# A change to a kernel

A Trainium2 kernel in raw Bass. Each change is traced through the code before it is run; then its result is given, and at the end why.

## The kernel

This version passes the check below. Parts that the changes do not touch are left out, as marked.

~~~python
from contextlib import ExitStack
import numpy as np
import concourse.bass as bass
from concourse import mybir
FP32 = mybir.dt.float32
FP32R = mybir.dt.float32r
BF16 = mybir.dt.bfloat16
I32 = mybir.dt.int32
U32 = mybir.dt.uint32
ALU = mybir.AluOpType
ACT = mybir.ActivationFunctionType
B, T, DM = 8, 128, 512
P = 128
KC = DM // P
E, R0 = 8, 16
R1, R3 = 32, 16
HQ, HK, D = 32, 8, 128
REP = HQ // HK
PAGES, PSIZE, NPP = 64, 32, 16
L = NPP * PSIZE
NK = L + T
KT = NK // P
KCT = L // P
N_IT = HK * B
EPS = 1e-6
LANG_BIAS, SCALING0, SCALING1, SCALING3 = 5.0, 2.0, 0.5, 2.0
MASKED = -1e30
# ... lines 28 to 36 stand in the diff
C3 = float(np.float32(TWO_PI - C1 - C2))
ROUND = float(1.5 * 2**23)
PI_BELOW = float(np.float32(3.1415925))
def ge(eng, sem, value):
    if isinstance(value, int) and value <= 0:
        return
    eng.wait_ge(sem, value)
def wait_apart(eng, sem, value, passed):
    eng.wait_ge(sem, value)
    if not isinstance(value, int):
        eng.sem_inc(passed, 1)
def matmul3(pe, out, lhs, rhs, start, stop):
    pe.matmul(out, lhs[0], rhs[0], start=start, stop=False)
    pe.matmul(out, lhs[0], rhs[1], start=False, stop=False)
    return pe.matmul(out, lhs[1], rhs[0], start=False, stop=stop)
def f32(ap):
    return ap.bitcast(FP32)
def build(nc, x, xT, W, a1, b1, a3, b3, bcat0, bias3, kv_cache, table, q_w, k_w, inv_freq, ids, out):
    ctx = ExitStack()
    with ctx:
        def sb(name, shape, dt=FP32):
            return ctx.enter_context(nc.sbuf_tensor(name, shape, dt))
        def sem(name):
            return ctx.enter_context(nc.semaphore(name))
        resid = sb("resid", [P, B, DM])
        xTr = sb("xTr", [P, B, KC, T])
        WH = sb("WH", [P, 2 * WG], FP32R)
        WL = sb("WL", [P, 2 * WG], FP32R)
        Wraw = sb("Wraw", [P, WPIECE])
        ident = sb("ident", [P, P])
        tabs = sb("tabs", [P, B, 4, D])
        mask_all = sb("mask_all", [P, B, L], BF16)
        mask = sb("mask", [P, NK], BF16)
        adapters = sb("adapters", [P, B * KC * R1])
        adapter_rows = sb("adapter_rows", [P, 2 * B + 1], U32)
        select = sb("select", [P, 2, B])
        chosen = sb("chosen", [P, 2])
        key_rows = sb("key_rows", [P, N_IT * KCT], U32)
        rows = sb("rows", [P, KCT], U32)
        biasb = sb("biasb", [P, DM])
        neg_half = sb("neg_half", [P, 8])
        XH = sb("XH", [P, KC, T], FP32R)
        XL = sb("XL", [P, KC, T], FP32R)
        KV = sb("KV", [P, KT, 2 * D])
        VH = sb("VH", [P, KT, D], FP32R)
        VL = sb("VL", [P, KT, D], FP32R)
        KTH = sb("KTH", [P, NK], FP32R)
        KTL = sb("KTL", [P, NK], FP32R)
        QTH = sb("QTH", [P, REP * T], FP32R)
        QTL = sb("QTL", [P, REP * T], FP32R)
        rt1 = sb("rt1", [P, (REP + 1) * D])
        rt2 = sb("rt2", [P, (REP + 1) * D])
        roped = sb("roped", [P, (REP + 1) * D])
        knew = sb("knew", [P, D])
        S = sb("S", [P, REP, NK])
        PH = sb("PH", [P, 3, REP * T], FP32R)
        PL = sb("PL", [P, 3, REP * T], FP32R)
        OH = sb("OH", [P, REP * T], FP32R)
        OL = sb("OL", [P, REP * T], FP32R)
# ... lines 96 to 103 left out
        SP = [ctx.enter_context(nc.psum_tensor(f"SP{i}", [P, 1024], FP32)) for i in range(2)]
        PP = [ctx.enter_context(nc.psum_tensor(f"PP{i}", [P, 512], FP32)) for i in range(2)]
        MA = ctx.enter_context(nc.psum_tensor("MA", [P, 512], FP32))
        MB = ctx.enter_context(nc.psum_tensor("MB", [P, 512], FP32))
        def wcol(piece):
            return ((piece + NPIECE) % (2 * NPIECE)) * WPIECE
        passed = sem("passed")
        def piece_col(i):
            return ((i + 2 * NPIECE) % (2 * NPIECE)) * WPIECE
        def split(eng, hi, lo, src, hi_done, count):
            eng.tensor_scalar(hi, src, 1.0, 1.0, ALU.mult, ALU.mult).then_inc(hi_done, 1)
            wait_apart(eng, hi_done, count, passed)
            return eng.tensor_tensor(lo, src, f32(hi), ALU.subtract)
# ... lines 117 to 393 stand in the diff
        nc.gpsimd.indirect_dma_start(v["adapters"][:, b * n:(b + 1) * n], None, a_rows, bass.IndirectOffsetOnAxis(
            ap=v["adapter_rows"][:, layer * B + b:layer * B + b + 1], axis=0)).then_inc(loaded, 16)
    if layer:
        nc.gpsimd.indirect_dma_start(v["adapters"][:, B * n:B * n + DM], None, v["b3"], bass.IndirectOffsetOnAxis(
            ap=v["adapter_rows"][:, 2 * B:2 * B + 1], axis=0)).then_inc(loaded, 16)
def over_batches(eng, body):
    half = B // 2
    body(0, 0, 0)
    body(1, 1, half)
    with eng.Fori(1, half - 1) as m:
        body(2 * m, 0, m)
        body(2 * m + 1, 1, m + half)
    body(B - 2, 0, half - 1)
# ... lines 407 to 412 stand in the diff
    SP, PP, MT = v["SP"], v["PP"], (v["MA"], v["MB"])
    kv = v["KV"][:, :, :].rearrange("p a b -> p (a b)")
    S = v["S"]
    select = v["select"][:, layer, :]
    groups = B * rank // P
    n = KC * rank
# ... lines 419 to 421 left out
    Braw = v["adapters"][:, B * n:B * n + DM] if layer else kv[:, 0:DM]
    flat = lambda t: v[t][:, :, :].rearrange("p a b -> p (a b)")[:, 0:KC * P]
    hi_lo = [(v["QTH"][:, :], v["QTL"][:, :]), (flat("VH"), flat("VL"))][0:groups]
    A = [[t.rearrange("p (c r) -> p c r", c=KC) for t in pair] for pair in hi_lo]
    A4 = [[t.rearrange("p (c b r) -> p c b r", c=KC, b=per) for t in pair] for pair in hi_lo]
    BH, BL = v["PH"][:, 0, :], v["PL"][:, 0, :]
    X = [[t[:, :, :].rearrange("p c t -> p (c t)") for t in (XH, XL)], [v[t][:, 0:DM] for t in ("KTH", "KTL")]]
    xs = [S[:, u, 0:DM] for u in range(2)]
    y = [S[:, 2 + u, 0:DM] for u in range(2)]
# ... lines 431 to 439 stand in the diff
    def row(b):
        return resid[:, bass.ds(b, 1), :].rearrange("p a d -> p (a d)")
# ... lines 442 to 468 stand in the diff
                if exists(k - 2):
                    ge(act, xT_done, k - 1)
                    ge(act, y_done, k - 1)
                act.activation(xs[u], row(b), ACT.Copy).then_inc(x_copied, 1)
            def high_xT(k, u):
                act.wait_ge(xT_done, k + 1)
                ge(act, base_done, k - 1)
                act.activation(X[u][0], MT[u][:, :], ACT.Copy).then_inc(xT_high, 1)
            def high_low(k, u):
# ... lines 478 to 480 left out
                act.activation(low[u][0], PP[u][:, 0:T], ACT.Copy, scale=chosen[:, u:u + 1]).then_inc(low_high, 1)
            def keep_yT(k, u, b):
                act.wait_ge(yT_done, k + 1)
                act.activation(xTr[:, bass.ds(b, 1), :, :].rearrange("p a c t -> p (a c t)"), SP[u][:, DM:2 * DM],
                               ACT.Copy).then_inc(yT_kept, 1)
            def step(k, u, b):
                high_low(k, u)
# ... lines 488 to 496 stand in the diff
            for g in range(groups):
                act.activation(A4[g][0], Araw[g], ACT.Copy).then_inc(ab_high, 1)
            high_xT(0, 0)
            if not last_layer:
                act.wait_ge(b_loaded, 16 * per)
            act.activation(BH, Braw, ACT.Copy).then_inc(ab_high, 1)
# ... lines 503 to 506 left out
        def _(dve):
            def choose(k, u, b):
                dve.tensor_copy(chosen[:, u:u + 1], select[:, bass.ds(b, 1)]).then_inc(chosen_done, 1)
# ... lines 510 to 516 left out
            def add(k, u):
                dve.wait_ge(base_done, k + 1)
                if last_layer:
                    dve.wait_ge(x_biased, k + 1)
                    ge(dve, stored[u], 16 * (k // 2))
                else:
                    ge(dve, y_kept, k - 1)
                    ge(dve, yT_done, k - 1)
                    dve.wait_ge(x_copied, k + 1)
                dve.tensor_tensor(y[u], SP[u][:, 0:DM], xo[u] if last_layer else xs[u], ALU.add).then_inc(y_done, 1)
# ... lines 527 to 533 stand in the diff
            for g in range(groups):
                dve.wait_ge(ab_high, g + 1)
                dve.tensor_tensor(A4[g][1], Araw[g], f32(A4[g][0]), ALU.subtract).then_inc(ab_split, 1)
            low_xT(0, 0)
            dve.wait_ge(ab_high, groups + 1)
            dve.tensor_tensor(BL, Braw, f32(BH), ALU.subtract).then_inc(ab_split, 1)
            over_batches(dve, step)
        @block.tensor
        def _(pe):
# ... lines 543 to 554 left out
            def x_of(u, c):
                return X[u][0][:, c * T:(c + 1) * T], X[u][1][:, c * T:(c + 1) * T]
# ... lines 557 to 564 left out
            def times_w(k, u, chunks):
                if chunks[0] == 0:
                    ge(pe, y_done, k - 1)
                for c in chunks:
                    at = wbase + c * DM
                    matmul3(pe, SP[u][:, 0:DM], x_of(u, c), (WH[:, at:at + DM], WL[:, at:at + DM]), c == 0, False)
            def times_b(k, u):
                pe.wait_ge(low_split, k + 1)
                if isinstance(k, int) and k == 0:
                    pe.wait_ge(ab_split, groups + 1)
                matmul3(pe, SP[u][:, 0:DM], low[u], (BH, BL), False, True).then_inc(base_done, 1)
            def step(k, u, b):
                times_a(k, u)
                times_w(k, u, range(KC // 2))
                if exists(k + 1):
                    transpose_x(k + 1, 1 - u)
                times_w(k, u, range(KC // 2, KC))
                if not last_layer and exists(k - 1):
                    transpose_y(k - 1, 1 - u)
                times_b(k, u)
# ... lines 585 to 588 left out
def attention(nc, sem, v):
    (resid, xTr, XH, XL, WH, WL, Wraw, ident, tabs, mask_all, mask, KV, key_rows, rows, VH, VL, KTH, KTL, QTH, QTL, rt1, rt2,
     roped, knew, S, PH, PL, OH, OL, squares, ssq, var, rstd, mx, nbias, rsum, rinv, SP, PP, MA, MB,
     neg_half) = (v[k] for k in (
         "resid xTr XH XL WH WL Wraw ident tabs mask_all mask KV key_rows rows VH VL KTH KTL QTH QTL rt1 rt2 "
         "roped knew S PH PL OH OL squares ssq var rstd mx nbias rsum rinv SP PP MA MB neg_half").split())
    kv_cache, W = v["kv_cache"], v["W"]
# ... lines 596 to 610 left out
    with nc.Block() as block:
        @block.sync
        def _(sp):
            def load_piece(i):
                p = i + NPIECE
                sp.dma_start(Wraw[:, :], W[bass.ds(p // NPIECE, 1), :, bass.ds((p % NPIECE) * WPIECE, WPIECE)]
                             .rearrange("g p n -> p (g n)")).then_inc(w_loaded, 16)
# ... lines 618 to 748 left out
        def _(dve):
# ... lines 750 to 753 left out
            def rope_mults(j, at, n, src, table, read):
                wide = [P, n, D]
                x3 = src.rearrange("p (h d) -> p h d", h=n)
                for k, t in enumerate((rt1, rt2)):
                    last = dve.tensor_tensor(t[:, at:at + n * D].rearrange("p (h d) -> p h d", h=n), x3,
# ... lines 759 to 982 left out
def kernel(**inputs):
    import concourse.bacc as bacc
    from concourse.bass_utils import run_bass_kernel_spmd
    a = {k: np.asarray(x) for k, x in inputs.items()}
    def chunks(w):
# ... lines 988 to 994 stand in the diff
    W[HK + 1, :, W_BASE3:] = chunks(a["L3_cond_W"]).reshape(P, -1)
    for g in range(HK):
        rows = slice(g * REP * D, (g + 1) * REP * D)
        kv = np.concatenate([a["L2_cond_Wk"][g * D:(g + 1) * D], a["L2_cond_Wv"][g * D:(g + 1) * D]], 0)
        W[g + 1, :, W_Q:W_KV] = chunks(a["L2_cond_Wq"][rows]).reshape(P, -1)
# ... lines 1000 to 1029 left out
~~~

## The check

Each version is built for the chip and then run in the instruction-level simulator with its race detector on. The run must end, and the outputs must be finite and agree with the reference within bounds. A version can fail by a data race, a semaphore race, a deadlock, NaN or inf, wrong values, a read of memory that it has not written, or a refusal by the build. The simulator fills memory that was never written with NaN and refuses most reads of bytes that still belong to an earlier tile.

## Change 1, to the kernel above

~~~diff
--- before.py
+++ after.py
@@ -28,9 +28,9 @@
 WG = 5120
 NPIECE = 8
 WPIECE = WG // NPIECE
+AR = E * R0 + E
 W_Q, W_KV, W_O = 0, KC * REP * D, KC * (REP * D + 2 * D)
-W_BASE0, W_AR, W_BASE1, W_BASE3 = 0, KC * DM, W_O, W_O
-AR = E * R0 + E
+W_AR, W_BASE0, W_BASE1, W_BASE3 = 0, KC * AR, W_O, W_O
 TWO_PI = 2 * np.pi
 C1 = 6.28125
 C2 = float(np.float32(int((TWO_PI - C1) * 2.0**21) / 2.0**21))
@@ -117,277 +117,313 @@
         def low_part(lo, hi, src):
             return nc.gpsimd.tensor_tensor(lo, src, f32(hi), ALU.subtract)
         adapters1_in, adapters3_in = sem("adapters1_in"), sem("adapters3_in")
-        setup(nc, sem, locals())
         layer0(nc, sem, locals())
         lora_layer(nc, sem, locals(), "l1", 0, R1, W_BASE1 + WG, adapters1_in, 16 * B, None)
         attention(nc, sem, locals())
         lora_layer(nc, sem, locals(), "l3", 1, R3, W_BASE3, adapters3_in, 16 * (B + 1), out)
-def setup(nc, sem, v):
-    ident, tabs, mask_all, mask, neg_half, WH, WL, Wraw = (
-        v[k] for k in ("ident", "tabs", "mask_all", "mask", "neg_half", "WH", "WL", "Wraw"))
-    ang, turns, red = (v["S"][:, i, 0:B * D // 2].rearrange("p (b f) -> p b f", b=B) for i in range(3))
-    cosv = v["S"][:, 3, 0:B * D // 2].rearrange("p (b f) -> p b f", b=B)
-    sinv = v["rt2"][:, 0:B * D // 2].rearrange("p (b f) -> p b f", b=B)
-    redc = v["roped"][:, 0:B * D // 2].rearrange("p (b f) -> p b f", b=B)
-    keyno = v["rt1"][:, 0:L]
-    invf = v["knew"][:, 0:D // 2]
-    qw, kw = v["rt1"][:, 512:640], v["KV"][:, 0, 0:D]
-    seqi = v["KV"][:, 1, 0:B].bitcast(I32)
-    seqf, pos, tokno, key_in_page = (v["KV"][:, 2, 16 * i:16 * i + B] for i in range(4))
-    adapter_i = v["KV"][:, 1, 32:32 + 2 * B].bitcast(I32)
-    adapter_f, picked = v["KV"][:, 1, 64:64 + 2 * B], v["KV"][:, 1, 96:96 + B]
-    slot, batch_in_4 = (v["KV"][:, 1, 112 + 16 * i:112 + 16 * i + n] for i, n in ((0, 2), (1, B)))
-    b_row, batch_no = v["KV"][:, 1, 144:145], v["KV"][:, 1, 160:160 + B]
-    pages_i = v["KV"][:, 3, 0:B * KCT].bitcast(I32)
-    pages, first_rows = (v["KV"][:, 4, 32 * i:32 * i + B * KCT] for i in range(2))
-    loaded, w_loaded, const, w_high, w_low, step, sin_done, cos_done, tok_in, pages_in, rows_found = (
-        sem(f"setup_{n}") for n in ("loaded", "w_loaded", "const", "w_high", "w_low", "step", "sin", "cos", "tok", "pages", "rows"))
-    ids = v["ids"]
-    n_ids = 2 * B
+def layer0(nc, sem, v):
+    ident, tabs, mask_all, mask, neg_half, WH, WL, Wraw, resid, xTr, XH, XL, KV, S, select = (v[k] for k in (
+        "ident tabs mask_all mask neg_half WH WL Wraw resid xTr XH XL KV S select").split())
+    SP, PP, MT, rt1, rt2, roped, knew = v["SP"], v["PP"], (v["MA"], v["MB"]), v["rt1"], v["rt2"], v["roped"], v["knew"]
+    NH = E * R0
+    flat_tabs = tabs[:, :, :, :].rearrange("p b n d -> p (b n d)")
+    third = (KC * AR + KC * DM) // 2
+    ends = [0, third, 2 * third, 3 * third, 3 * third + WPIECE, WG]
+    part_raw = [flat_tabs[:, 0:third], flat_tabs[:, third:2 * third], flat_tabs[:, 2 * third:3 * third], Wraw[:, :],
+                v["adapters"][:, 0:ends[5] - ends[4]]]
+    w = WG
+    part_hi_lo = [(WH[:, w + ends[i]:w + ends[i + 1]], WL[:, w + ends[i]:w + ends[i + 1]]) for i in range(5)]
+    def pairs(t):
+        return t.rearrange("p (b f) -> p b f", b=B)
+    N2 = B * D // 2
+    ang, turns, red, cosv = (pairs(S[:, i, 0:N2]) for i in range(4))
+    Braw = S[:, :, N2:N2 + P]
+    sinv, redc = pairs(rt2[:, 0:N2]), pairs(roped[:, 0:N2])
+    keyno = rt1[:, 0:L]
+    invf = knew[:, 0:D // 2]
+    qw, kw = rt1[:, 512:640], KV[:, 0, 0:D]
+    ids_i, ids_f = KV[:, 1, 0:4 * B].bitcast(I32), KV[:, 1, 32:32 + 4 * B]
+    adapter_f, seqf, lang = ids_f[:, 0:2 * B], ids_f[:, 2 * B:3 * B], ids_f[:, 3 * B:4 * B]
+    picked, slot, b_row, batch_in_side, batch_no = (
+        KV[:, 1, 64 + 16 * i:64 + 16 * i + n] for i, n in enumerate((B, 2, 1, B, B)))
+    pos, tokno, key_in_page = (KV[:, 2, 16 * i:16 * i + B] for i in range(3))
+    pages_i = KV[:, 3, 0:B * KCT].bitcast(I32)
+    pages, first_rows = (KV[:, 4, 32 * i:32 * i + B * KCT] for i in range(2))
+    enum, lang_bias = rt2[:, 512:512 + B * E], roped[:, 512:512 + B * E]
+    all8 = lambda t: t.rearrange("p (b e) -> p b e", b=B)
+    small = [[KV[:, 0, 128 + 64 * u + 8 * i:136 + 64 * u + 8 * i] for i in range(8)] for u in range(2)]
+    diff, ediff, esum, w0, w1 = ([KV[:, 2, 128 + 8 * u + i:129 + 8 * u + i] for u in range(2)] for i in range(5))
+    hg = [KV[:, 3 + u, 128:128 + NH] for u in range(2)]
+    X = [[t[:, :, :].rearrange("p c t -> p (c t)") for t in (XH, XL)], [v[t][:, 0:DM] for t in ("KTH", "KTL")]]
+    H = [(v["OH"][:, u * NH:(u + 1) * NH], v["OL"][:, u * NH:(u + 1) * NH]) for u in range(2)]
+    BH, BL = v["PH"][:, 0, :], v["PL"][:, 0, :]
+    names = ("const ids_in invf_in norms_in x0T_in xT_in x_in pages_in b_in zeros part_high part_split rest_split b_high b_split "
+             "trig angles sines misc rows_found x_high x_split routed base logits top place diff exp index w0 w1 g gated hT "
+             "hT_high hT_split lora added").split()
+    (const, ids_in, invf_in, norms_in, x0T_in, xT_in, x_in, pages_in, b_in, zeros, part_high, part_split, rest_split, b_high,
+     b_split, trig, angles, sines, misc, rows_found, x_high, x_split, routed, base_done, logits_done, top_done, place_done,
+     diff_done, exp_done, index_done, w0_done, w1_done, g_done, gated, hT_done, hT_high, hT_split, lora_done, added) = (
+         sem(f"l0_{n}") for n in names)
+    part_in = [sem(f"l0_part{i}_in") for i in range(5)]
+    N_CONST = 5 + P // PSIZE
+    exists = step_exists
+    def batch(t, b):
+        return t[:, bass.ds(b, 1), :].rearrange("p a d -> p (a d)")
+    def batch_xT(b):
+        return xTr[:, bass.ds(b, 1), :, :].rearrange("p a c t -> p (a c t)")
     with nc.Block() as block:
         @block.sync
         def _(sp):
+            sp.dma_start(ids_i, v["ids"].partition_broadcast(P)).then_inc(ids_in, 16)
+            for i in range(5):
+                sp.dma_start(part_raw[i], v["W"][0, :, ends[i]:ends[i + 1]]).then_inc(part_in[i], 16)
+                if i == 1:
+                    sp.dma_start(Braw, v["bcat0"].rearrange("k (a n) -> k a n", a=REP)).then_inc(b_in, 16)
             for q in range(P // PSIZE):
                 sp.dma_start(pages_i[q * PSIZE:(q + 1) * PSIZE, :], v["table"][q, :].partition_broadcast(PSIZE))\
                     .then_inc(pages_in, 16)
-            for i in range(NPIECE):
-                if i:
-                    sp.wait_ge(w_low, i)
-                sp.dma_start(Wraw[:, :], v["W"][0, :, i * WPIECE:(i + 1) * WPIECE]).then_inc(w_loaded, 16)
-            sp.wait_ge(w_loaded, 16 * NPIECE)
-            sp.wait_ge(pages_in, 16 * P // PSIZE)
         @block.scalar
         def _(act):
-            for dst, src in (
-                (seqi, ids[n_ids:n_ids + B].partition_broadcast(P)),
-                (invf, v["inv_freq"].partition_broadcast(P)),
-                (qw, v["q_w"].partition_broadcast(P)),
-                (kw, v["k_w"].partition_broadcast(P)),
-                (v["xTr"][:, :, :, :], v["xT"]),
-                (v["resid"][:, :, :], v["x"].rearrange("b t d -> t b d")),
-                (v["biasb"][:, :], v["bias3"].partition_broadcast(P)),
-                (adapter_i, ids[0:n_ids].partition_broadcast(P)),
-            ):
-                act.dma_start(dst, src).then_inc(loaded, 16)
-            act.wait_ge(step, 8)
-            act.activation(sinv, red, ACT.Sin).then_inc(sin_done, 1)
-            act.wait_ge(step, 12)
-            act.activation(cosv, redc, ACT.Sin).then_inc(cos_done, 1)
-            act.wait_ge(loaded, 16 * 8)
+            def high_x(k, u, b):
+                ge(act, base_done, k - 1)
+                act.activation(X[u][0], batch_xT(b), ACT.Copy).then_inc(x_high, 1)
+            def high_part(i):
+                act.wait_ge(part_in[i], 16)
+                act.activation(part_hi_lo[i][0], part_raw[i], ACT.Copy).then_inc(part_high, 1)
+            def high_h(k, u):
+                act.wait_ge(hT_done, k + 1)
+                ge(act, lora_done, k - 1)
+                act.activation(H[u][0], MT[u][:, 0:NH], ACT.Copy).then_inc(hT_high, 1)
+            def step(k, u, b):
+                if past_first(k) and exists(k + 1):
+                    high_x(k + 1, 1 - u, batch_after(u, b))
+                act.wait_ge(diff_done, k + 1)
+                act.activation(ediff[u], diff[u], ACT.Exp).then_inc(exp_done, 1)
+                if exists(k - 1):
+                    high_h(k - 1, 1 - u)
+            act.dma_start(invf, v["inv_freq"].partition_broadcast(P)).then_inc(invf_in, 16)
+            act.dma_start(xTr[:, 0, :, :], v["xT"][:, 0, :, :]).then_inc(x0T_in, 16)
+            act.dma_start(xTr[:, 1:B, :, :], v["xT"][:, 1:B, :, :]).then_inc(xT_in, 16)
+            act.wait_ge(x0T_in, 16)
+            high_x(0, 0, 0)
+            high_part(0)
+            high_part(1)
+            act.dma_start(resid[:, :, :], v["x"].rearrange("b t d -> t b d")).then_inc(x_in, 16)
+            for dst, src in ((qw, v["q_w"]), (kw, v["k_w"]), (v["biasb"][:, :], v["bias3"])):
+                act.dma_start(dst, src.partition_broadcast(P)).then_inc(norms_in, 16)
+            act.wait_ge(xT_in, 16)
+            high_x(1, 1, B // 2)
+            act.wait_ge(b_in, 16)
+            act.activation(BH.rearrange("p (a n) -> p a n", a=REP), Braw, ACT.Copy).then_inc(b_high, 1)
+            for i in range(2, 5):
+                high_part(i)
+            act.wait_ge(angles, 1)
+            act.activation(sinv, red, ACT.Sin).then_inc(sines, 1)
+            act.activation(cosv, redc, ACT.Sin).then_inc(sines, 1)
+            over_batches(act, step)
+            high_h(B - 1, 1)
+            act.wait_ge(norms_in, 48)
         @block.gpsimd
         def _(pool):
-            pool.iota(keyno, pattern=[[1, L]], base=0, channel_multiplier=0,
-                      allow_small_or_imprecise_dtypes=True).then_inc(const, 1)
-            pool.iota(tokno[:, 0:1], pattern=[[0, 1]], base=0, channel_multiplier=1,
-                      allow_small_or_imprecise_dtypes=True).then_inc(const, 1)
-            pool.iota(batch_no, pattern=[[1, B]], base=0, channel_multiplier=0,
-                      allow_small_or_imprecise_dtypes=True).then_inc(const, 1)
-            pool.iota(batch_in_4, pattern=[[0, B * R1 // P], [1, P // R1]], base=0, channel_multiplier=0,
-                      allow_small_or_imprecise_dtypes=True).then_inc(const, 1)
+            def iota(out, pattern, per_partition):
+                pool.iota(out, pattern=pattern, base=0, channel_multiplier=per_partition,
+                          allow_small_or_imprecise_dtypes=True).then_inc(const, 1)
+            iota(tokno[:, 0:1], [[0, 1]], 1)
+            iota(enum, [[0, B], [1, E]], 0)
+            iota(batch_no, [[1, B]], 0)
+            iota(batch_in_side, [[0, B * R1 // P], [1, P // R1]], 0)
+            iota(keyno, [[1, L]], 0)
             for q in range(P // PSIZE):
-                pool.wait_ge(const, 4 + q)
-                pool.iota(key_in_page[q * PSIZE:(q + 1) * PSIZE, 0:1], pattern=[[0, 1]], base=0, channel_multiplier=1,
-                          allow_small_or_imprecise_dtypes=True).then_inc(const, 1)
-            pool.wait_ge(const, 4 + P // PSIZE)
-            pool.memset(ident[:, :], 0.0).then_inc(tok_in, 1)
-            wait_apart(pool, tok_in, 1, v["passed"])
+                pool.wait_ge(const, 5 + q)
+                iota(key_in_page[q * PSIZE:(q + 1) * PSIZE, 0:1], [[0, 1]], 1)
+            pool.wait_ge(const, N_CONST)
+            pool.memset(ident[:, :], 0.0).then_inc(zeros, 1)
+            pool.wait_ge(zeros, 1)
             pool.affine_select(out=ident[:, :], in_=ident[:, :], compare_op=ALU.not_equal, fill=1.0, base=0,
-                               pattern=[[-1, P]], channel_multiplier=1)
+                               pattern=[[-1, P]], channel_multiplier=1).then_inc(zeros, 1)
             pool.memset(neg_half[:, :], -0.5)
             pool.memset(mask[:, :], 0.0)
-            for i in range(NPIECE):
-                wait_apart(pool, w_loaded, 16 * (i + 1), v["passed"])
-                c = v["wcol"](i)
-                v["split"](pool, WH[:, c:c + WPIECE], WL[:, c:c + WPIECE], Wraw[:, :], w_high, i + 1).then_inc(w_low, 1)
+            for i in range(2, 5):
+                wait_apart(pool, part_high, i + 1, v["passed"])
+                v["low_part"](part_hi_lo[i][1], part_hi_lo[i][0], part_raw[i]).then_inc(rest_split, 1)
             pool.wait_ge(rows_found, 1)
+            pool.wait_ge(rest_split, 3)
             load_adapters(nc, v, 0, v["a1"], R1, v["adapters1_in"])
+            pool.wait_ge(norms_in, 48)
+            pool.wait_ge(sines, 2)
+            full = [P, B, 2, D // 2]
+            for n, (t, norm) in enumerate(((cosv, qw), (sinv, qw), (cosv, kw), (sinv, kw))):
+                pool.tensor_tensor(tabs[:, :, n, :].rearrange("p b (a f) -> p b a f", a=2),
+                                   t.unsqueeze(2).broadcast_to(full),
+                                   norm.rearrange("p (a f) -> p a f", a=2).unsqueeze(1).broadcast_to(full), ALU.mult)
         @block.vector
         def _(dve):
-            count = [0]
-            def done(ins):
-                count[0] += 1
-                ins.then_inc(step, 1)
-                dve.wait_ge(step, count[0])
-            half = [P, B, D // 2]
-            dve.wait_ge(loaded, 16 * 8)
-            dve.wait_ge(const, 4 + P // PSIZE)
-            done(dve.tensor_copy(seqf, seqi))
-            done(dve.tensor_scalar(pos, seqf, tokno[:, 0:1], None, ALU.add))
-            done(dve.tensor_tensor(ang, pos.unsqueeze(2).broadcast_to(half), invf.unsqueeze(1).broadcast_to(half),
-                                   ALU.mult))
-            done(dve.tensor_scalar(turns, ang, float(1 / TWO_PI), ROUND, ALU.mult, ALU.add))
-            done(dve.tensor_scalar(turns, turns, ROUND, None, ALU.subtract))
-            done(dve.scalar_tensor_tensor(out=red, in0=turns, scalar=-C1, in1=ang, op0=ALU.mult, op1=ALU.add))
-            done(dve.scalar_tensor_tensor(out=ang, in0=turns, scalar=-C2, in1=red, op0=ALU.mult, op1=ALU.add))
-            done(dve.scalar_tensor_tensor(out=red, in0=turns, scalar=-C3, in1=ang, op0=ALU.mult, op1=ALU.add))
-            done(dve.tensor_scalar(redc, red, float(np.pi / 2), None, ALU.add))
-            done(dve.tensor_scalar(turns, redc, PI_BELOW, -TWO_PI, ALU.is_gt, ALU.mult))
-            done(dve.tensor_tensor(redc, redc, turns, ALU.add))
-            done(dve.tensor_scalar(redc, redc, PI_BELOW, -PI_BELOW, ALU.min, ALU.max))
-            dve.wait_ge(sin_done, 1)
-            dve.wait_ge(cos_done, 1)
-            full = [P, B, 2, D // 2]
-            for n, (trig, w) in enumerate(((cosv, qw), (sinv, qw), (cosv, kw), (sinv, kw))):
-                dve.tensor_tensor(tabs[:, :, n, :].rearrange("p b (a f) -> p b a f", a=2),
-                                  trig.unsqueeze(2).broadcast_to(full),
-                                  w.rearrange("p (a f) -> p a f", a=2).unsqueeze(1).broadcast_to(full), ALU.mult)
-            dve.wait_ge(pages_in, 16 * P // PSIZE)
-            done(dve.tensor_copy(pages, pages_i))
-            done(dve.tensor_scalar(first_rows, pages, float(PSIZE), key_in_page[:, 0:1], ALU.mult, ALU.add))
-            for g in range(HK):
-                dve.tensor_scalar(v["key_rows"][:, g * B * KCT:(g + 1) * B * KCT], first_rows,
-                                  float(g * PAGES * PSIZE), None, ALU.add)
-            select = v["select"]
-            done(dve.tensor_copy(adapter_f, adapter_i))
-            for i, r in enumerate((R1, R3)):
-                dve.tensor_scalar(slot[:, i:i + 1], tokno[:, 0:1], 1.0 / r, -(r - 1) / (2 * r), ALU.mult, ALU.add)
-            done(dve.tensor_scalar(v["adapter_rows"][:, 0:2 * B], adapter_f, float(P), tokno[:, 0:1], ALU.mult, ALU.add))
-            done(dve.tensor_scalar(slot, slot, ROUND, None, ALU.add))
-            done(dve.tensor_scalar(slot, slot, ROUND, None, ALU.subtract))
-            done(dve.tensor_scalar(select[:, 1, :], batch_no, slot[:, 1:2], None, ALU.is_equal))
-            dve.tensor_tensor_reduce(out=picked, in0=select[:, 1, :], in1=adapter_f[:, B:2 * B], scale=1.0, scalar=0.0,
-                                     op0=ALU.mult, op1=ALU.add, accum_out=b_row).then_inc(step, 1)
-            count[0] += 1
-            dve.wait_ge(step, count[0])
-            done(dve.tensor_scalar(b_row, b_row, slot[:, 1:2], None, ALU.subtract))
-            done(dve.tensor_scalar(v["adapter_rows"][:, 2 * B:2 * B + 1], b_row, float(R3), tokno[:, 0:1],
-                                   ALU.mult, ALU.add))
-            done(dve.tensor_scalar(select[:, 1, :], select[:, 1, :], SCALING3, None, ALU.mult))
-            done(dve.tensor_scalar(select[:, 0, :], batch_in_4, slot[:, 0:1], SCALING1, ALU.is_equal, ALU.mult))
-            dve.sem_inc(rows_found, 1)
+            count = {trig: 0, misc: 0}
+            def done(ins, chain):
+                count[chain] += 1
+                ins.then_inc(chain, 1)
+                dve.wait_ge(chain, count[chain])
+            def reduce_angles():
+                half = [P, B, D // 2]
+                dve.wait_ge(ids_in, 16)
+                dve.wait_ge(const, N_CONST)
+                done(dve.tensor_copy(ids_f, ids_i), trig)
+                done(dve.tensor_scalar(pos, seqf, tokno[:, 0:1], None, ALU.add), trig)
+                dve.wait_ge(invf_in, 16)
+                done(dve.tensor_tensor(ang, pos.unsqueeze(2).broadcast_to(half),
+                                       invf.unsqueeze(1).broadcast_to(half), ALU.mult), trig)
+                done(dve.tensor_scalar(turns, ang, float(1 / TWO_PI), ROUND, ALU.mult, ALU.add), trig)
+                done(dve.tensor_scalar(turns, turns, ROUND, None, ALU.subtract), trig)
+                done(dve.scalar_tensor_tensor(out=red, in0=turns, scalar=-C1, in1=ang, op0=ALU.mult, op1=ALU.add), trig)
+                done(dve.scalar_tensor_tensor(out=ang, in0=turns, scalar=-C2, in1=red, op0=ALU.mult, op1=ALU.add), trig)
+                done(dve.scalar_tensor_tensor(out=red, in0=turns, scalar=-C3, in1=ang, op0=ALU.mult, op1=ALU.add), trig)
+                done(dve.tensor_scalar(redc, red, float(np.pi / 2), None, ALU.add), trig)
+                done(dve.tensor_scalar(turns, redc, PI_BELOW, -TWO_PI, ALU.is_gt, ALU.mult), trig)
+                done(dve.tensor_tensor(redc, redc, turns, ALU.add), trig)
+                dve.tensor_scalar(red, red, PI_BELOW, -PI_BELOW, ALU.min, ALU.max)
+                dve.tensor_scalar(redc, redc, PI_BELOW, -PI_BELOW, ALU.min, ALU.max).then_inc(angles, 1)
+            def find_rows():
+                for i, r in enumerate((R1, R3)):
+                    last = dve.tensor_scalar(slot[:, i:i + 1], tokno[:, 0:1], 1.0 / r, -(r - 1) / (2 * r),
+                                             ALU.mult, ALU.add)
+                done(last, misc)
+                done(dve.tensor_scalar(slot, slot, ROUND, None, ALU.add), misc)
+                done(dve.tensor_scalar(slot, slot, ROUND, None, ALU.subtract), misc)
+                dve.tensor_scalar(select[:, 0, :], batch_in_side, slot[:, 0:1], SCALING1, ALU.is_equal, ALU.mult)
+                done(dve.tensor_scalar(select[:, 1, :], batch_no, slot[:, 1:2], None, ALU.is_equal), misc)
+                done(dve.tensor_tensor_reduce(out=picked, in0=select[:, 1, :], in1=adapter_f[:, B:2 * B], scale=1.0,
+                                              scalar=0.0, op0=ALU.mult, op1=ALU.add, accum_out=b_row), misc)
+                dve.tensor_scalar(select[:, 1, :], select[:, 1, :], SCALING3, None, ALU.mult)
+                done(dve.tensor_scalar(b_row, b_row, slot[:, 1:2], None, ALU.subtract), misc)
+                dve.tensor_scalar(v["adapter_rows"][:, 2 * B:2 * B + 1], b_row, float(R3), tokno[:, 0:1],
+                                  ALU.mult, ALU.add)
+                dve.tensor_scalar(v["adapter_rows"][:, 0:2 * B], adapter_f, float(P), tokno[:, 0:1],
+                                  ALU.mult, ALU.add).then_inc(rows_found, 1)
+                dve.wait_ge(pages_in, 16 * P // PSIZE)
+                done(dve.tensor_copy(pages, pages_i), misc)
+                done(dve.tensor_scalar(first_rows, pages, float(PSIZE), key_in_page[:, 0:1], ALU.mult, ALU.add), misc)
+                for g in range(HK):
+                    dve.tensor_scalar(v["key_rows"][:, g * B * KCT:(g + 1) * B * KCT], first_rows,
+                                      float(g * PAGES * PSIZE), None, ALU.add)
+                done(dve.tensor_tensor(all8(lang_bias), all8(enum), lang.unsqueeze(2).broadcast_to([P, B, E]),
+                                       ALU.is_equal), misc)
+                done(dve.tensor_scalar(lang_bias, lang_bias, LANG_BIAS, None, ALU.mult), misc)
+            def low_part_of(i):
+                dve.wait_ge(part_high, i + 1)
+                dve.tensor_tensor(part_hi_lo[i][1], part_raw[i], f32(part_hi_lo[i][0]), ALU.subtract)\
+                    .then_inc(part_split, 1)
+            def low_x(k, u, b):
+                dve.wait_ge(x_high, k + 1)
+                dve.tensor_tensor(X[u][1], batch_xT(b), f32(X[u][0]), ALU.subtract).then_inc(x_split, 1)
+            def choose(k, u, b):
+                logit, top, place, place_f = (small[u][i] for i in range(4))
+                dve.wait_ge(routed, k + 1)
+                dve.tensor_tensor(logit, PP[u][:, NH:AR], lang_bias[:, bass.ds(b * E, E)], ALU.add)\
+                    .then_inc(logits_done, 1)
+                wait_apart(dve, logits_done, k + 1, v["passed"])
+                dve.max(top, logit).then_inc(top_done, 1)
+                dve.wait_ge(top_done, k + 1)
+                dve.tensor_tensor(diff[u], top[:, 1:2], top[:, 0:1], ALU.subtract).then_inc(diff_done, 1)
+                wait_apart(dve, diff_done, k + 1, v["passed"])
+                dve.max_index(place.bitcast(U32), top, logit).then_inc(place_done, 1)
+                dve.wait_ge(place_done, k + 1)
+                dve.tensor_copy(place_f, place.bitcast(U32)).then_inc(index_done, 1)
+            def gate(k, u):
+                place_f, g0, g1 = (small[u][i] for i in (3, 4, 5))
+                dve.wait_ge(exp_done, k + 1)
+                dve.tensor_scalar(esum[u], ediff[u], 1.0, None, ALU.add).then_inc(w0_done, 1)
+                dve.wait_ge(w0_done, 2 * k + 1)
+                dve.reciprocal(w0[u], esum[u]).then_inc(w0_done, 1)
+                dve.wait_ge(index_done, k + 1)
+                dve.wait_ge(w0_done, 2 * k + 2)
+                dve.tensor_tensor(w1[u], w0[u], ediff[u], ALU.mult).then_inc(w1_done, 1)
+                dve.tensor_scalar(g0, enum[:, 0:E], place_f[:, 0:1], w0[u], ALU.is_equal, ALU.mult)
+                dve.wait_ge(w1_done, k + 1)
+                dve.tensor_scalar(g1, enum[:, 0:E], place_f[:, 1:2], w1[u], ALU.is_equal, ALU.mult).then_inc(g_done, 1)
+                dve.wait_ge(g_done, 2 * k + 1)
+                dve.tensor_tensor(g0, g0, g1, ALU.add).then_inc(g_done, 1)
+                dve.wait_ge(g_done, 2 * k + 2)
+                ge(dve, hT_done, k - 1)
+                dve.scalar_tensor_tensor(out=hg[u].rearrange("p (e r) -> p e r", e=E),
+                                         in0=PP[u][:, 0:NH].rearrange("p (e r) -> p e r", e=E), scalar=SCALING0,
+                                         in1=g0.unsqueeze(2).broadcast_to([P, E, R0]), op0=ALU.mult,
+                                         op1=ALU.mult).then_inc(gated, 1)
+            def low_h(k, u):
+                dve.wait_ge(hT_high, k + 1)
+                dve.tensor_tensor(H[u][1], MT[u][:, 0:NH], f32(H[u][0]), ALU.subtract).then_inc(hT_split, 1)
+            def add(k, u, b):
+                dve.wait_ge(lora_done, k + 1)
+                dve.tensor_tensor(batch(resid, b), SP[u][:, 0:DM], batch(resid, b), ALU.add).then_inc(added, 1)
+            def step(k, u, b):
+                choose(k, u, b)
+                if past_first(k) and exists(k + 1):
+                    low_x(k + 1, 1 - u, batch_after(u, b))
+                gate(k, u)
+                if exists(k - 1):
+                    low_h(k - 1, 1 - u)
+                    if isinstance(k, int) and k == 1:
+                        dve.wait_ge(x_in, 16)
+                    add(k - 1, 1 - u, batch_before(u, b))
+            reduce_angles()
+            low_x(0, 0, 0)
+            low_part_of(0)
+            low_part_of(1)
+            low_x(1, 1, B // 2)
+            dve.wait_ge(b_high, 1)
+            dve.tensor_tensor(BL.rearrange("p (a n) -> p a n", a=REP), Braw,
+                              f32(BH).rearrange("p (a n) -> p a n", a=REP), ALU.subtract).then_inc(b_split, 1)
+            find_rows()
+            over_batches(dve, step)
+            low_h(B - 1, 1)
+            add(B - 1, 1, B - 1)
             for b in range(B):
                 dve.tensor_scalar(mask_all[:, b, :], keyno, seqf[:, b:b + 1], MASKED, ALU.is_ge, ALU.mult)
-def layer0(nc, sem, v):
-    resid, xTr, XH, XL, WH, WL, Wraw, ident = (v[k] for k in ("resid", "xTr", "XH", "XL", "WH", "WL", "Wraw", "ident"))
-    SP, PP, MA, MB = v["SP"], v["PP"], v["MA"], v["MB"]
-    NH = E * R0
-    h_all = v["S"][:, :, :].rearrange("p a b -> p (a b)")[:, 0:B * NH].rearrange("p (b n) -> p b n", b=B)
-    logits = v["rt1"][:, 0:B * E].rearrange("p (b e) -> p b e", b=B)
-    small = v["rt2"]
-    onehot, gates, g2, top, idf, enum = (
-        small[:, 64 * i:64 * i + B * E].rearrange("p (b e) -> p b e", b=B) for i in range(6))
-    topi = v["roped"][:, 0:B * E].bitcast(U32).rearrange("p (b e) -> p b e", b=B)
-    lang_i = v["roped"][:, 64:64 + B].bitcast(I32)
-    lang, diff, ediff, esum, w0, w1 = (v["roped"][:, 128 + 16 * i:128 + 16 * i + B] for i in range(6))
-    hg = v["knew"]
-    BH, BL = v["PH"][:, 0, :], v["PL"][:, 0, :]
-    Braw = v["KV"][:, :, :].rearrange("p a b -> p (a b)")[:, 0:DM]
-    HH, HL = v["OH"][:, 0:NH], v["OL"][:, 0:NH]
-    names = ("x_high", "x_split", "w_loaded", "w_high", "w_low", "base_done", "read", "loaded", "b_high", "b_split",
-             "enum", "step", "exp", "gated", "hT", "hT_high", "hT_split", "lora_done", "added")
-    (x_high, x_split, w_loaded, w_high, w_low, base_done, read, loaded, b_high, b_split,
-     enum_done, step, exp_done, gated, hT_done, hT_high, hT_split, lora_done, added) = (sem(f"l0_{n}") for n in names)
-    n_ids = 2 * B
-    w = WG
-    with nc.Block() as block:
-        @block.sync
-        def _(sp):
-            sp.dma_start(lang_i, v["ids"][n_ids + B:n_ids + 2 * B].partition_broadcast(P)).then_inc(loaded, 16)
-            sp.dma_start(Braw, v["bcat0"]).then_inc(loaded, 16)
-            for i in range(NPIECE):
-                if i:
-                    sp.wait_ge(w_low, i)
-                sp.dma_start(Wraw[:, :], v["W"][1, :, i * WPIECE:(i + 1) * WPIECE]).then_inc(w_loaded, 16)
-            sp.wait_ge(loaded, 32)
-        @block.gpsimd
-        def _(pool):
-            pool.iota(enum, pattern=[[0, B], [1, E]], base=0, channel_multiplier=0,
-                      allow_small_or_imprecise_dtypes=True).then_inc(enum_done, 1)
-            wait_apart(pool, loaded, 32, v["passed"])
-            v["split"](pool, BH, BL, Braw, b_high, 1).then_inc(b_split, 1)
-            with pool.Fori(0, B) as b:
-                wait_apart(pool, x_high, b + 1, v["passed"])
-                v["low_part"](XL[:, :, :], XH[:, :, :], xTr[:, bass.ds(b, 1), :, :]).then_inc(x_split, 1)
-                wait_apart(pool, w_high, b + 1, v["passed"])
-                v["low_part"](WL[:, bass.ds(b * WPIECE, WPIECE)], WH[:, bass.ds(b * WPIECE, WPIECE)], Wraw[:, :])\
-                    .then_inc(w_low, 1)
         @block.tensor
         def _(pe):
-            with pe.Fori(0, B) as b:
-                pe.wait_ge(x_split, b + 1)
-                pe.wait_ge(read, 2 * b)
+            def x_of(u, c):
+                return X[u][0][:, c * T:(c + 1) * T], X[u][1][:, c * T:(c + 1) * T]
+            def route(k, u):
+                pe.wait_ge(x_split, k + 1)
+                ge(pe, gated, k - 1)
                 for c in range(KC):
-                    base = w + W_BASE0 + c * DM
-                    matmul3(pe, SP[0][:, 0:DM], (XH[:, c, :], XL[:, c, :]), (WH[:, base:base + DM], WL[:, base:base + DM]),
-                            c == 0, c == KC - 1)
-                for c in range(KC):
-                    ar = w + W_AR + c * AR
-                    last = matmul3(pe, SP[1][:, 0:AR], (XH[:, c, :], XL[:, c, :]), (WH[:, ar:ar + AR], WL[:, ar:ar + AR]),
-                                   c == 0, c == KC - 1)
-                last.then_inc(base_done, 1)
-            pe.wait_ge(b_split, 1)
-            with pe.Fori(0, B) as b:
-                pe.wait_ge(gated, b + 1)
-                pe.transpose(PP[0][:, 0:P], hg[:, :], ident[:, :]).then_inc(hT_done, 1)
-                pe.wait_ge(hT_split, b + 1)
-                pe.wait_ge(added, b)
-                matmul3(pe, SP[0][:, 0:DM], (HH, HL), (BH, BL), True, True).then_inc(lora_done, 1)
-        @block.scalar
-        def _(act):
-            with act.Fori(0, B) as b:
-                act.wait_ge(base_done, b)
-                act.activation(XH[:, :, :].rearrange("p c t -> p (c t)"),
-                               xTr[:, bass.ds(b, 1), :, :].rearrange("p a c t -> p (a c t)"), ACT.Copy)\
-                    .then_inc(x_high, 1)
-                act.wait_ge(w_loaded, 16 * b + 16)
-                act.activation(WH[:, bass.ds(b * WPIECE, WPIECE)], Wraw[:, :], ACT.Copy).then_inc(w_high, 1)
-            act.wait_ge(step, 5)
-            act.activation(ediff, diff, ACT.Exp).then_inc(exp_done, 1)
-            with act.Fori(0, B) as b:
-                act.wait_ge(hT_done, b + 1)
-                act.activation(HH, PP[0][:, 0:P], ACT.Copy).then_inc(hT_high, 1)
-        @block.vector
-        def _(dve):
-            with dve.Fori(0, B) as b:
-                dve.wait_ge(base_done, b + 1)
-                row = resid[:, bass.ds(b, 1), :].rearrange("p a d -> p (a d)")
-                dve.tensor_tensor(row, SP[0][:, 0:DM], row, ALU.add).then_inc(read, 1)
-                hl = h_all[:, bass.ds(b, 1), :].rearrange("p a d -> p (a d)")
-                dve.tensor_copy(hl, SP[1][:, 0:NH])
-                dve.tensor_copy(logits[:, bass.ds(b, 1), :].rearrange("p a d -> p (a d)"), SP[1][:, NH:AR])\
-                    .then_inc(read, 1)
-            dve.wait_ge(read, 2 * B)
-            dve.wait_ge(loaded, 32)
-            dve.wait_ge(enum_done, 1)
-            count = [0]
-            def done(ins):
-                count[0] += 1
-                ins.then_inc(step, 1)
-                dve.wait_ge(step, count[0])
-            all8 = [P, B, E]
-            done(dve.tensor_copy(lang, lang_i))
-            done(dve.tensor_tensor(onehot, enum, lang.unsqueeze(2).broadcast_to(all8), ALU.is_equal))
-            done(dve.scalar_tensor_tensor(out=logits, in0=onehot, scalar=LANG_BIAS, in1=logits, op0=ALU.mult,
-                                          op1=ALU.add))
-            for b in range(B):
-                ins = dve.max(top[:, b, :], logits[:, b, :])
-            done(ins)
-            done(dve.tensor_tensor(diff, top[:, :, 1], top[:, :, 0], ALU.subtract))
-            for b in range(B):
-                ins = dve.max_index(topi[:, b, :], top[:, b, :], logits[:, b, :])
-            done(ins)
-            dve.tensor_copy(idf, topi)
-            dve.wait_ge(exp_done, 1)
-            done(dve.tensor_scalar(esum, ediff, 1.0, None, ALU.add))
-            done(dve.reciprocal(w0, esum))
-            done(dve.tensor_tensor(w1, w0, ediff, ALU.mult))
-            dve.tensor_tensor(gates, enum, idf[:, :, 0:1].broadcast_to(all8), ALU.is_equal)
-            done(dve.tensor_tensor(g2, enum, idf[:, :, 1:2].broadcast_to(all8), ALU.is_equal))
-            done(dve.tensor_tensor(gates, gates, w0.unsqueeze(2).broadcast_to(all8), ALU.mult))
-            done(dve.tensor_tensor(g2, g2, w1.unsqueeze(2).broadcast_to(all8), ALU.mult))
-            done(dve.tensor_tensor(gates, gates, g2, ALU.add))
-            done(dve.tensor_scalar(gates, gates, SCALING0, None, ALU.mult))
-            with dve.Fori(0, B) as b:
-                dve.wait_ge(hT_done, b)
-                dve.tensor_tensor(hg[:, :].rearrange("p (e r) -> p e r", e=E),
-                                  h_all[:, bass.ds(b, 1), :].rearrange("p a (e r) -> p (a e) r", e=E),
-                                  gates[:, bass.ds(b, 1), :].rearrange("p a e -> p (a e)").unsqueeze(2)
-                                  .broadcast_to([P, E, R0]), ALU.mult).then_inc(gated, 1)
-                dve.wait_ge(hT_high, b + 1)
-                dve.tensor_tensor(HL, PP[0][:, 0:P], f32(HH), ALU.subtract).then_inc(hT_split, 1)
-                dve.wait_ge(lora_done, b + 1)
-                row = resid[:, bass.ds(b, 1), :].rearrange("p a d -> p (a d)")
-                dve.tensor_tensor(row, SP[0][:, 0:DM], row, ALU.add).then_inc(added, 1)
+                    at = w + W_AR + c * AR
+                    last = matmul3(pe, PP[u][:, 0:AR], x_of(u, c), (WH[:, at:at + AR], WL[:, at:at + AR]), c == 0,
+                                   c == KC - 1)
+                last.then_inc(routed, 1)
+            def times_w(k, u, chunks):
+                if chunks[0] == 0:
+                    ge(pe, added, k - 1)
+                for c in chunks:
+                    at = w + W_BASE0 + c * DM
+                    last = matmul3(pe, SP[u][:, 0:DM], x_of(u, c), (WH[:, at:at + DM], WL[:, at:at + DM]), c == 0, False)
+                if chunks[-1] == KC - 1:
+                    last.then_inc(base_done, 1)
+            def transpose_h(k, u):
+                pe.wait_ge(gated, k + 1)
+                ge(pe, hT_split, k - 1)
+                if isinstance(k, int) and k == 0:
+                    pe.wait_ge(zeros, 2)
+                pe.transpose(MT[u][:, 0:NH], hg[u], ident[:, :]).then_inc(hT_done, 1)
+            def times_b(k, u):
+                pe.wait_ge(hT_split, k + 1)
+                if isinstance(k, int) and k == 0:
+                    pe.wait_ge(b_split, 1)
+                matmul3(pe, SP[u][:, 0:DM], H[u], (BH, BL), False, True).then_inc(lora_done, 1)
+            def step(k, u, b):
+                if isinstance(k, int) and k == 0:
+                    pe.wait_ge(part_split, 1)
+                route(k, u)
+                if isinstance(k, int) and k == 0:
+                    pe.wait_ge(part_split, 2)
+                times_w(k, u, range(KC // 2))
+                if exists(k - 1):
+                    transpose_h(k - 1, 1 - u)
+                times_w(k, u, range(KC // 2, KC))
+                if exists(k - 1):
+                    times_b(k - 1, 1 - u)
+            over_batches(pe, step)
+            transpose_h(B - 1, 1)
+            times_b(B - 1, 1)
 def load_adapters(nc, v, layer, a_rows, rank, loaded):
     n = KC * rank
     for b in range(B):
@@ -407,6 +443,12 @@
     body(B - 1, 1, B - 1)
 def step_exists(k):
     return not isinstance(k, int) or 0 <= k < B
+def past_first(k):
+    return not isinstance(k, int) or k > 0
+def batch_after(u, b):
+    return b + B // 2 if u == 0 else b - B // 2 + 1
+def batch_before(u, b):
+    return b + B // 2 - 1 if u == 0 else b - B // 2
 def lora_layer(nc, sem, v, name, layer, rank, wbase, loaded, n_loads, out):
     resid, xTr, XH, XL, WH, WL, ident, chosen = (
         v[k] for k in ("resid", "xTr", "XH", "XL", "WH", "WL", "ident", "chosen"))
@@ -431,9 +473,11 @@
     xo = [kv[:, u * DM:(u + 1) * DM] for u in range(2)]
     low = [(v["OH"][:, u * T:(u + 1) * T], v["OL"][:, u * T:(u + 1) * T]) for u in range(2)]
     names = ("ab_high", "ab_split", "x_copied", "x_biased", "xT", "xT_high", "xT_split", "low", "chosen",
-             "low_high", "low_split", "base", "y", "yT", "yT_kept", "y_kept", "stored0", "stored1", "b_loaded")
+             "low_high", "low_split", "base", "y", "yT", "yT_kept", "y_kept", "stored0", "stored1", "b_loaded",
+             "w_loaded", "w_high", "w_split")
     (ab_high, ab_split, x_copied, x_biased, xT_done, xT_high, xT_split, low_done, chosen_done,
-     low_high, low_split, base_done, y_done, yT_done, yT_kept, y_kept, stored0, stored1, b_loaded) = (sem(f"{name}_{m}") for m in names)
+     low_high, low_split, base_done, y_done, yT_done, yT_kept, y_kept, stored0, stored1, b_loaded, w_loaded,
+     w_high, w_split) = (sem(f"{name}_{m}") for m in names)
     stored = stored0, stored1
     last_layer = out is not None
     exists = step_exists
@@ -442,27 +486,36 @@
     with nc.Block() as block:
         @block.sync
         def _(sp):
-            def step(k, u, b):
+            def load_piece(k, u, b):
+                ge(sp, w_split, k)
+                sp.dma_start(v["Wraw"][:, :], v["W"][1, :, bass.ds(k * WPIECE, WPIECE)]).then_inc(w_loaded, 16)
+            def store(k, u, b):
                 sp.wait_ge(y_done, k + 1)
                 sp.dma_start(out[bass.ds(b, 1), :, :].rearrange("a t d -> (a t) d"), y[u])\
                     .then_inc(stored[u], 16)
             if last_layer:
-                over_batches(sp, step)
+                over_batches(sp, store)
                 for u in range(2):
                     sp.wait_ge(stored[u], 16 * B // 2)
             else:
                 for q in range(per):
                     sp.dma_start(Braw[q * rank:(q + 1) * rank, :], v["b1"]).then_inc(b_loaded, 16)
+                over_batches(sp, load_piece)
         @block.gpsimd
         def _(pool):
             def keep(k, u, b):
                 wait_apart(pool, y_done, k + 1, v["passed"])
                 pool.tensor_copy(row(b), y[u]).then_inc(y_kept, 1)
+            def split_and_keep(k, u, b):
+                wait_apart(pool, w_high, k + 1, v["passed"])
+                at = bass.ds(k * WPIECE, WPIECE)
+                v["low_part"](WL[:, at], WH[:, at], v["Wraw"][:, :]).then_inc(w_split, 1)
+                keep(k, u, b)
             def add_bias(k, u, b):
                 if exists(k - 2):
                     wait_apart(pool, y_done, k - 1, v["passed"])
                 pool.tensor_tensor(xo[u], row(b), v["biasb"][:, :], ALU.add).then_inc(x_biased, 1)
-            over_batches(pool, add_bias if last_layer else keep)
+            over_batches(pool, add_bias if last_layer else split_and_keep)
         @block.scalar
         def _(act):
             def copy_x(k, u, b):
@@ -488,9 +541,12 @@
                 if exists(k + 1):
                     high_xT(k + 1, 1 - u)
                 if not last_layer and exists(k - 1):
-                    keep_yT(k - 1, 1 - u, b + B // 2 - 1 if u == 0 else b - B // 2)
+                    keep_yT(k - 1, 1 - u, batch_before(u, b))
                 if exists(k + 2):
                     copy_x(k + 2, u, b + 1)
+                if not last_layer:
+                    act.wait_ge(w_loaded, 16 * k + 16)
+                    act.activation(WH[:, bass.ds(k * WPIECE, WPIECE)], v["Wraw"][:, :], ACT.Copy).then_inc(w_high, 1)
             copy_x(0, 0, 0)
             copy_x(1, 1, B // 2)
             act.wait_ge(loaded, n_loads)
@@ -527,7 +583,7 @@
             def step(k, u, b):
                 low_low(k, u)
                 if exists(k + 1):
-                    choose(k + 1, 1 - u, b + B // 2 if u == 0 else b - B // 2 + 1)
+                    choose(k + 1, 1 - u, batch_after(u, b))
                     low_xT(k + 1, 1 - u)
                 add(k, u)
             choose(0, 0, 0)
@@ -988,7 +1044,7 @@
         return w.T.reshape(-1, P, w.shape[0]).transpose(1, 0, 2)
     f = np.float32
     W = np.zeros((HK + 2, P, WG), f)
-    W[0, :, W_BASE0:W_AR] = chunks(a["L0_cond_W"]).reshape(P, -1)
+    W[0, :, W_BASE0:W_BASE0 + KC * DM] = chunks(a["L0_cond_W"]).reshape(P, -1)
     ar = np.concatenate([a["L0_cond_A"].reshape(E * R0, DM), a["L0_cond_Wr"]], 0)
     W[0, :, W_AR:W_AR + KC * AR] = chunks(ar).reshape(P, -1)
     W[0, :, W_BASE1:] = chunks(a["L1_cond_W"]).reshape(P, -1)
~~~

### Trace

1. The hunks, in order.
- Constants: AR moves up; W_AR = 0, W_BASE0 = KC*AR = 544.
- The `setup` block is folded into a new `layer0`. It uses `part_raw` in tabs, Wraw and adapters, constants in KV/rt1/rt2/roped/S, a double-buffered loop over PP, SP, MT, X, H and hg, and 44 semaphores.
- Helpers `past_first`, `batch_after`, `batch_before`.
- `lora_layer`: three more semaphores; l1 now loads and splits W[1] on sync, scalar and gpsimd.
- Host packing of W[0].

2. Layout. AR = 8*16+8 = 136, so the router and A take columns 0:544 and base takes 544:2592. `third` = 2592/2 = 1296, and `ends` = 0, 1296, 2592, 3888, 4528, 5120. Three thirds fill 3888 of 4096 columns of tabs; part 3 is 640 = WPIECE; part 4 is 592 of 1024 columns of adapters. W_BASE1 = 4*768 = 3072, beyond 2592. The host line `W_BASE0:W_BASE0 + KC * DM` agrees. WH is written at WG onward, where l1's `W_BASE1 + WG` reads.

3. Do the scratch views overlap?
- S: 0:512 for angles, 512:640 for Braw.
- rt1: keyno 0:512, qw 512:640. rt2: sinv 0:512, enum 512:576. roped: redc and lang_bias likewise.
- KV row 0: kw 0:128, small 128:256. Row 1: ids 0:64, then picked 64, slot 80, b_row 96, batch_in_side 112, batch_no 128. Row 2: pos, tokno and key_in_page below 40, diff and the rest from 128. Rows 3 and 4: pages below 64, hg 128:256.
All are disjoint.

4. Names against semaphores: 39 words and 39 targets, in the same order. The three added in `lora_layer` are appended on both sides. The known new total is 44 + 44; attention's count is left out.

5. Could Pool overwrite tabs while parts 0 and 1 are still being read? Pool waits `sines` 2, which needs only `angles`, an increment that precedes `low_part_of(0)` on Vector. That alone would not order it. Earlier, however, Pool has `pool.wait_ge(rows_found, 1)`, set inside `find_rows()` after both low parts and several `done` waits. The Trainium skill states that the VectorE queue is strict FIFO. ScalarE's reads precede those low parts through `part_high`. Part 2 is covered by `pool.wait_ge(rest_split, 3)`, and so is adapters before `load_adapters`; part 4's scalar read came before `part_high` 5.

6. Do the merged constants reach their readers?
- `const` reaches 5+4 = 9 = N_CONST, awaited by Vector before any iota is read.
- `ids_in`, `invf_in`, `pages_in` 64 and `norms_in` 48 are totals of their DMAs, and the parts have separate semaphores, so no intermediate total is used as one transfer's completion.
- `angles` sits on the second clamp; the first clamp is earlier in the same queue.
- In `find_rows`, select[:, 1] is scaled only after the reduce's `done`. b_row is subtracted after that same wait.
- ident is awaited by `zeros` 2, and resid by `x_in` before the first add.

7. Batch order. `over_batches` gives (0,0,0), (1,1,4), (2,0,1), (3,1,5), ... (7,1,7). `batch_after(1,4)` = 1, `batch_after(0,3)` = 7, `batch_before(0,1)` = 4, `batch_before(1,7)` = 3. All match.

8. First trips, for a deadlock.
- PE k=0: part_split 1, x_split 1, routed 1, part_split 2, base_done 1.
- Vector k=0: choose, diff_done 1; ScalarE exp_done 1; gated 1.
- PE k=1: route needs x_split 2 from the prologue; then transpose_h(0), hT_done 1; base_done 2; times_b(0) waits hT_split 1.
- ScalarE k=1: high_x(2) needs base_done 1; diff_done 2; exp; high_h(0) needs hT_done 1.
- Vector k=1: choose(1), low_x(2), gate(1), low_h(0), add(0) on lora_done 1.
Each wait points to something issued earlier. Does low_h(0) after gate(1) cycle? gate(1) needs exp_done 2, which ScalarE gives before high_h(0), and that needs only gated 1. No cycle arises.

9. Middle trip k=4, and reuse. route(4) waits gated 3, which follows step 2's last PP[0] read. times_w(4) waits added 3. high_x(4) waits base_done 3, which also follows route(2). hg[0] is rewritten after hT_done 3. transpose_h(4) waits hT_split 3; high_h(4) waits lora_done 3. diff[0] is rewritten only after gate(2) saw exp_done 3. Last: PE transpose_h(7) and times_b(7), ScalarE high_h(7), Vector low_h(7) and add(7); counts end at 8.

10. PSUM. SP[u] uses its first bank, PP[u] and MT[u] one each, so the open SP group, the transposes and the routing lie in different banks. The skill's rule that `first_mm` clears its whole bank therefore hurts no open group. Within a bank, low_h follows hT_high, so ScalarE and Vector never read MT[u] together. The PSUM input of `gate`, `choose` and `add` is one each; Pool touches none.

11. Gate arithmetic. w0 = 1/(1+e), w1 = w0*e, g0+g1 by index, times SCALING0 and h: the old formula. w0_done runs 2k+1, 2k+2 and g_done the same; each dependent read has its wait. g0's write has no increment but precedes g1's on the queue. Two pointer scalars are both fp32. `max` gets eight elements.

12. l1's load. DMA(k) waits w_split k, and ScalarE waits w_loaded 16k+16. Pool's low part follows w_high k+1, and so also ScalarE's Wraw read. It writes columns 0:5120 while PE reads from 8192. Could Pool's `keep` stall it? add(k) waits y_kept k-1, that is keep(k-2), which needs w_high k-1 at the end of ScalarE step k-2; that needs y_done k-1 from add(k-2). DMA(k) needs split(k-1), behind keep(k-2), which is also add(k-2). The chain descends. At k=7 no copy_x remains.

13. Unseen: the ids tensor's length, which the old slices take to 4*B = 32, matching ids_i. Sequencer waits with loop values follow forms that lora already uses; `max` and `max_index` have wait_apart.

14. No fault stands. The riskiest new access is Pool's write of tabs over the raw weights, closed by `pool.wait_ge(rows_found, 1)` together with `rest_split` 3. A build refusal over the new Vector operands is the remaining doubt; the forecast is a pass.

Verdict before the run: it passes the check (chance of passing: 85 in 100).

### Result

The version passed the check.

## Why change 1 passed

A near version failed with a semaphore race:

~~~text
SemaphoreRace: Pool (I-186) increments semaphore 114:l0_part_split from 2 to 3 and is not ordered after PE (I-567)'s wait for it >= 1, which can be met by DVE (I-255) (incremented it to 1) and also by this update: on hardware the wait may pass after either.
~~~

From that version to this one:

~~~diff
--- before.py
+++ after.py
@@ -158,8 +158,8 @@
     H = [(v["OH"][:, u * NH:(u + 1) * NH], v["OL"][:, u * NH:(u + 1) * NH]) for u in range(2)]
     BH, BL = v["PH"][:, 0, :], v["PL"][:, 0, :]
-    names = ("const ids_in invf_in norms_in x0T_in xT_in x_in pages_in b_in zeros part_high part_split b_high b_split "
+    names = ("const ids_in invf_in norms_in x0T_in xT_in x_in pages_in b_in zeros part_high part_split rest_split b_high b_split "
              "trig angles sines misc rows_found x_high x_split routed base logits top place diff exp index w0 w1 g gated hT "
              "hT_high hT_split lora added").split()
-    (const, ids_in, invf_in, norms_in, x0T_in, xT_in, x_in, pages_in, b_in, zeros, part_high, part_split, b_high,
+    (const, ids_in, invf_in, norms_in, x0T_in, xT_in, x_in, pages_in, b_in, zeros, part_high, part_split, rest_split, b_high,
      b_split, trig, angles, sines, misc, rows_found, x_high, x_split, routed, base_done, logits_done, top_done, place_done,
      diff_done, exp_done, index_done, w0_done, w1_done, g_done, gated, hT_done, hT_high, hT_split, lora_done, added) = (
@@ -246,7 +246,7 @@
             for i in range(2, 5):
                 wait_apart(pool, part_high, i + 1, v["passed"])
-                v["low_part"](part_hi_lo[i][1], part_hi_lo[i][0], part_raw[i]).then_inc(part_split, 1)
+                v["low_part"](part_hi_lo[i][1], part_hi_lo[i][0], part_raw[i]).then_inc(rest_split, 1)
             pool.wait_ge(rows_found, 1)
-            pool.wait_ge(part_split, 5)
+            pool.wait_ge(rest_split, 3)
             load_adapters(nc, v, 0, v["a1"], R1, v["adapters1_in"])
             pool.wait_ge(norms_in, 48)
~~~

It passes because each weight-split semaphore has one incrementing engine. In `layer0`, Vector's `low_part_of(0)` and `low_part_of(1)` raise `part_split`. Pool's loop over parts 2 to 4 raises `rest_split`, by `.then_inc(rest_split, 1)`, and Pool alone waits for it.

PE's `pe.wait_ge(part_split, 1)` and `pe.wait_ge(part_split, 2)` can therefore be met only by Vector. They show that parts 0 and 1, columns 0:2592 with the router, A and base weights, have their low halves.

The near version raised `part_split` from Pool as well and ended with `pool.wait_ge(part_split, 5)`. Pool's only gate there was `part_high`, a ScalarE count that waits for neither Vector's splits nor PE. Pool's parts could thus count before part 0 or 1 was split. The message says this of Pool (I-186), PE (I-567) and DVE (I-255): the wait for 1 can be met by DVE and "also by this update". Likely the PE instruction is `pe.wait_ge(part_split, 1)`; the message prints no source line.

The rule behind the message: an increment that a `wait_ge` does not count, but by which it can also be met, must be ordered after the wait or after the increments that the wait counts. On a chip the shared count could let PE read unsplit `WL` columns; not run.

The trace in hindsight. The forecast was right, but no step asked which engines raise `part_split`. Step 8 only counted it, and step 5 used `rest_split` for memory reuse, so the pass was reached without testing the risk that the near version shows.

Two steps have false words. Step 5: "needs only `angles`"; ScalarE issues the sines after `high_part(4)`, so they also follow `b_in` and the `part_in` waits. Step 8: "that needs only gated 1"; `transpose_h(0)` also has `pe.wait_ge(zeros, 2)`. Neither changes a conclusion.

Step 4's unseen attention semaphores and step 13's ids length rested on left-out lines. The pass settles both, and step 14's doubt about a build refusal.

To carry over. When a change divides split work between two engines, list for each awaited semaphore every engine that increments it, and check that a wait for the first parts cannot be met by the other engine's later parts before the first parts have counted.
